# A change to a kernel

A Trainium2 kernel in raw Bass. Each change is traced through the code before it is run; then its result is given, and at the end why.

## The inputs

From the reference program:

~~~python
kernel_name = 'mk_sandwich_d1_jaxref_r4_9863d5'
~~~

The reference program's inputs, by name, type and shape:

~~~text
L0_attn_hidden_states: float32 [2, 2048, 1024]
L0_attn_w_qkv: float32 [1536, 1024]
L0_attn_b_qkv: float32 [1536]
L0_attn_w_dense: float32 [1024, 1024]
L0_attn_b_dense: float32 [1024]
L0_ffn_W_base: float32 [1024, 1024]
L0_ffn_b_base: float32 [1024]
L0_ffn_W_router: float32 [8, 1024]
L0_ffn_A: float32 [8, 16, 1024]
L0_ffn_B: float32 [8, 1024, 16]
~~~

## The kernel

This version passes the check below. Parts that the changes do not touch are left out, as marked.

~~~python
from contextlib import ExitStack
import numpy as np
import concourse.bass as bass
from concourse import mybir
F32 = mybir.dt.float32
F32R = mybir.dt.float32r
BF16 = mybir.dt.bfloat16
ALU = mybir.AluOpType
ACT = mybir.ActivationFunctionType
AX = mybir.AxisListType
P = 128
BATCH, SEQ, HID = 2, 2048, 1024
HEADS, GROUPS = 32, 8
HD = HID // HEADS
QPG = HEADS // GROUPS
EXPERTS, RANK = 8, 16
ER = EXPERTS * RANK
KC = HID // P
TG = 512
NTG = BATCH * SEQ // TG
TPG = TG // P
UPB = SEQ // TG
QK_TILES = GROUPS + GROUPS * HD // P
BLOCK, LOCAL, VERT = 64, 16, 8
BPT = P // BLOCK
LT = LOCAL // BPT
# ... lines 27 to 29 left out
CREDIT = 16
def max_segments(tile):
    end = (tile + 1) * P
    if tile < LT:
        start, pieces = 0, []
        while end - start > 0:
            width = (end - start) % 512 or 512
            pieces.append((start, width))
            start += width
        return pieces
    start = (tile - LT) * P + BLOCK
    return [(start, BLOCK)] + [(start + BLOCK + i * 512, 512) for i in range(2)]
# ... lines 42 to 45 left out
def steps_of(unit):
    first = unit * TPG
    last = first + TPG - 1
    steps = []
    for key in range(0, last + 1):
# ... lines 51 to 53 left out
        mid = max(full - first + 1, 0) * P if full >= lo else start
        end = mid
        if first <= key + LT <= last:
            end = mid + (P if edge_is_vertical(key + LT) else BLOCK)
        if (BPT * key + 2) % VERT == 0 and has_vertical(last) and key + LT < last:
            end = TG
        if end > start:
            steps.append((key, start, mid, end))
    steps.sort(key=lambda s: (s[0] != first, s[0]))
    assert steps[0][1] == 0 and steps[0][2] == TG
    return steps
def project(nc, x, w_qk, b_qk, w_v, b_v, rope, ident, q_hi, q_lo, k_hi, k_lo, v_out):
    with ExitStack() as ctx:
        sb = lambda name, shape, dt=F32: ctx.enter_context(nc.sbuf_tensor(name, shape, dt))
        ps = lambda name: ctx.enter_context(nc.psum_tensor(name, [P, 512], F32))
        sem = lambda name: ctx.enter_context(nc.semaphore(name))
# ... lines 70 to 126 left out
        def loop_groups(eng, body):
# ... lines 128 to 130 left out
            for j in range(2):
                body(NTG - 2 + j, j, j == 1)
        block = ctx.enter_context(nc.Block())
        @block.sync
        def _(sp):
            for i in range(2):
                sp.sem_inc(qk_stored[i], CREDIT * 4)
                sp.sem_inc(v_stored[i], CREDIT)
# ... lines 139 to 150 left out
            def body(n, j, last):
                if not last:
                    sp.dma_start(cos_sin[1 - j][:], rope[bass.ds(n + 1, 1)].rearrange("o p a s -> (o p) a s")
                                 ).then_inc(rope_in[1 - j], 16)
                for r in range(QK_TILES):
                    m = n * QK_TILES + r
                    sp.wait_ge(lo_done, m + 1 + CREDIT)
                    for part, (dq, dk) in ((hi, (q_hi, k_hi)), (lo, (q_lo, k_lo))):
                        if r < GROUPS:
                            dst = dq[bass.ds(n * GROUPS + r, 1)].rearrange("o p s -> (o p) s")
                        else:
                            dst = dk[bass.ds(n * 2 + (r - GROUPS), 1)].rearrange("o p s -> (o p) s")
                        sp.dma_start(dst.bitcast(F32), part[r % 2][:].bitcast(F32)
                                     ).then_inc(qk_stored[r % 2], 16)
                    if r in MOVE_AT and not last and not (isinstance(n, int) and n + 2 > LAST):
                        t = MOVE_AT.index(r)
                        sp.wait_ge(xn_done, (n + 1) * TPG + t + 1)
                        sp.dma_start(xin[:, t, :], x_tile(n + 2, t)).then_inc(x_in[t], 16)
                for t in range(TPG):
                    sp.wait_ge(v_done, n * TPG + t + 1 + CREDIT)
                    sp.dma_start(v_out[bass.ds((n * TPG + t) * P, P), :], v_sb[t % 2][:]
                                 ).then_inc(v_stored[t % 2], 16)
            loop_groups(sp, body)
# ... lines 174 to 177 left out
        def _(pool):
            pool.sem_inc(sin_done, CREDIT)
            pool.memset(minus_half[:], -0.5).then_inc(rstd_done, 1)
            def group_rstd(n):
                pool.wait_ge(eps_done, n + 1)
                if isinstance(n, int) and n == 0:
# ... lines 184 to 186 left out
            def body(n, j, last):
                pool.wait_ge(rope_in[j], table_loads(n, j))
                if not last:
                    group_rstd(n + 1)
                for r in range(QK_TILES):
                    m = n * QK_TILES + r
                    pool.wait_ge(swap_done, m + 1)
                    pool.wait_ge(turned_done, m - 1 + CREDIT)
                    pool.tensor_tensor(with_sin[r % 2][:], swapped[r % 2][:], cos_sin[j][:, 1, :],
                                       ALU.mult).then_inc(sin_done, 1)
            loop_groups(pool, body)
        @block.scalar
        def _(act):
            act.sem_inc(raw_done, CREDIT)
            act.sem_inc(xt_done, CREDIT)
            def move(n, t, buf):
                for half in range(2):
                    act.wait_ge(tr_done, (n * TPG + t) * 2 + half + 1)
                    act.activation(x_t[buf][:, half * 4:half * 4 + 4, t * P:(t + 1) * P],
                                   ps_t[half][:].rearrange("p (k s) -> p k s", k=4),
                                   ACT.Copy).then_inc(xt_done, 1)
# ... lines 208 to 210 left out
            def body(n, j, last):
                def split_hi(r):
                    m = n * QK_TILES + r
                    act.wait_ge(turned_done, m + 1 + CREDIT)
                    act.wait_ge(qk_stored[r % 2], (n * (QK_TILES // 2) + r // 2) * 32 + CREDIT * 4)
                    act.activation(hi[r % 2][:], turned[r % 2][:], ACT.Copy,
                                   scale=SM_SCALE if r < GROUPS else 1.0).then_inc(hi_done, 1)
                for r in range(QK_TILES + 2):
                    if r < QK_TILES:
                        m = n * QK_TILES + r
                        act.wait_ge(qk_done, m + 1)
                        act.wait_ge(cos_done, m - 1 + CREDIT)
                        act.activation(raw[r % 2][:], ps_qk[(j * QK_TILES + r) % 4][:], ACT.Identity,
                                       bias=bqk[:, r:r + 1]).then_inc(raw_done, 1)
                    if r >= 2:
                        split_hi(r - 2)
                    if r in MOVE_AT and not last:
                        move(n + 1, MOVE_AT.index(r), 1 - j)
            loop_groups(act, body)
        @block.vector
        def _(dve):
            dve.sem_inc(turned_done, CREDIT)
            dve.sem_inc(lo_done, CREDIT)
            dve.sem_inc(cos_done, CREDIT)
            dve.sem_inc(v_done, CREDIT)
            def group_stats(n):
                for t in range(TPG):
                    dve.wait_ge(x_in[t], (n + 1) * 16)
                    for half in range(2):
                        last = dve.bn_stats(stats[:, t, half, :], xin[:, t, half * 512:(half + 1) * 512])
                    last.then_inc(stats_done, 1)
                for t in range(TPG):
                    dve.wait_ge(stats_done, n * TPG + t + 1)
                    dve.sem_inc(passed, 1)
                    last = dve.bn_aggr(mean_var[:, t, :], stats[:, t].rearrange("p a b -> p (a b)"))
                last.then_inc(aggr_done, 1)
                dve.wait_ge(aggr_done, n + 1)
                dve.tensor_scalar(var_eps[:], mean_var[:, :, 1], EPS, None, ALU.add).then_inc(eps_done, 1)
            def normalise(n, t):
                if t == 0:
                    dve.wait_ge(rstd_done, n + 2)
                if not (isinstance(n, int) and n == 0 and t < 2):
# ... lines 253 to 259 left out
            def body(n, j, last):
                dve.wait_ge(rope_in[j], table_loads(n, j))
                if not last:
                    group_stats(n + 1)
                for r in range(QK_TILES + 3):
                    if r < QK_TILES:
# ... lines 266 to 268 left out
                        dve.sem_inc(passed, 1)
# ... lines 270 to 274 left out
                    if r >= 3:
                        q = r - 3
                        dve.wait_ge(hi_done, n * QK_TILES + q + 1)
                        dve.scalar_tensor_tensor(lo[q % 2][:], turned[q % 2][:],
                                                 SM_SCALE if q < GROUPS else 1.0,
# ... lines 280 to 288 left out
                    if r in NORM_AT and not last:
                        normalise(n + 1, NORM_AT.index(r))
                for t in range(TPG):
                    dve.wait_ge(vps_done, n * TPG + t + 1)
                    dve.wait_ge(v_stored[t % 2], (n * 2 + t // 2) * 16 + CREDIT)
                    dve.tensor_tensor(v_sb[t % 2][:], ps_v[t % 2][:, 0:GROUPS * HD], bv[:],
                                      ALU.add).then_inc(v_done, 1)
            loop_groups(dve, body)
        @block.tensor
        def _(pe):
            def transposes(n, t):
                pe.wait_ge(xn_done, n * TPG + t + 1)
                for half in range(2):
                    pe.wait_ge(xt_done, (n * TPG + t - 1) * 2 + half + 1 + CREDIT)
                    for c in range(4):
                        k = half * 4 + c
                        last = pe.transpose(ps_t[half][:, c * P:(c + 1) * P],
                                            xn[t % 2][:, k * P:(k + 1) * P], idn[:])
                    last.then_inc(tr_done, 1)
# ... lines 308 to 312 left out
            def body(n, j, last):
                pe.wait_ge(xt_done, (n + 1) * TPG * 2 + CREDIT)
                for r in range(QK_TILES):
                    m = n * QK_TILES + r
                    pe.wait_ge(raw_done, m - 3 + CREDIT)
                    for k in range(KC):
                        mm = pe.matmul(ps_qk[(j * QK_TILES + r) % 4][:], wqk[:, k, r * P:(r + 1) * P],
                                       x_t[j][:, k, :], start=(k == 0), stop=(k == KC - 1))
                    mm.then_inc(qk_done, 1)
                    if r in MOVE_AT and not last:
                        transposes(n + 1, MOVE_AT.index(r))
                for t in range(TPG):
                    pe.wait_ge(v_done, n * TPG + t - 1 + CREDIT)
                    for k in range(KC):
                        mm = pe.matmul(ps_v[t % 2][:, 0:GROUPS * HD], x_t[j][:, k, t * P:(t + 1) * P],
                                       wv[:, k, :], start=(k == 0), stop=(k == KC - 1))
                    mm.then_inc(vps_done, 1)
            loop_groups(pe, body)
def attend(nc, masks, ident, q_hi, q_lo, k_hi, k_lo, v_in, o_out, sum_out, finish_weights):
    STEPS = [steps_of(u) for u in range(UPB)]
    NS = [len(s) for s in STEPS]
    CHUNKS = [[(tl, h, c) for h in range(QPG) for tl in range(TPG)
               for c in range(len(max_segments(u * TPG + tl)))] for u in range(UPB)]
    NCH = [len(c) for c in CHUNKS]
    UNITS = 2 * UPB
    step0 = [sum(NS[w % UPB] for w in range(u)) for u in range(UNITS + 1)]
    chunk0 = [sum(NCH[w % UPB] for w in range(u)) for u in range(UNITS + 1)]
    fixes = [[s for s in STEPS[u] if s[0] >= u * TPG or s[3] > s[2]] for u in range(UPB)]
# ... lines 341 to 347 stand in the diff
        sem = lambda name: ctx.enter_context(nc.semaphore(name))
        kp = [sb(f"kp{i}", [P, SEQ], F32R) for i in range(2)]
        qp = [sb(f"qp{i}", [P, QPG, TG], F32R) for i in range(4)]
        v1 = [sb(f"v1_{i}", [P, SEQ // P, 2 * HD]) for i in range(2)]
        probs = [[sb(f"probs{i}_{h}", [P, TG]) for h in range(QPG)] for i in range(2)]
        part_max = sb("part_max", [P, QPG * TPG, 3])
        neg_max = [sb(f"neg_max{i}", [P, QPG * TPG]) for i in range(2)]
        max_row = [sb(f"max_row{i}", [QPG * TPG, P], F32R) for i in range(2)]
        o_sb = [sb(f"o_sb{i}", [P, 2, TG]) for i in range(2)]
        idn = sb("idn_a", [P, P])
        idn_bf = sb("idn_bf", [P, P], BF16)
        mask_f = sb("mask_f", [P, P + BLOCK])
        mask_bf = sb("mask_bf", [P, P + BLOCK], BF16)
        ps_max = [ps(f"ps_max{i}") for i in range(2)]
        ps_s = [ps(f"ps_s{h}") for h in range(QPG)]
        ps_o = [ps(f"ps_o{i}") for i in range(2)]
        passed = sem("passed_a")
        consts_in = sem("consts_in_a")
        consts_bf = sem("consts_bf")
        ones_set = sem("ones_set")
# ... lines 368 to 374 stand in the diff
        rowt_done = sem("rowt_done")
        row_done = sem("row_done")
        scores_done = sem("scores_done")
        exp_done = sem("exp_done")
        fix_done = sem("fix_done")
        pv_done = sem("pv_done")
        o_done = sem("o_done")
# ... lines 382 to 395 stand in the diff
                             .rearrange("n o d s -> (o d) n s").bitcast(F32)
                             ).then_inc(k_in[j], 16)
# ... lines 398 to 473 stand in the diff
                            continue
                        for h in range(QPG):
                            pool.wait_ge(exp_done, (n * BODY_STEPS + step) * QPG + h + 1)
                            pool.sem_inc(passed, 1)
                            p = probs[step % 2][h]
                            if key >= (u % UPB) * TPG:
                                pool.affine_select(out=p[:, start:start + P], in_=p[:, start:start + P],
                                                   compare_op=ALU.is_ge, fill=0.0, base=0,
                                                   pattern=[[1, P]], channel_multiplier=-1
                                                   ).then_inc(fix_done, 1)
                            else:
                                pool.affine_select(out=p[:, mid:end], in_=p[:, mid:end],
# ... lines 486 to 492 stand in the diff
            act.sem_inc(o_done, CREDIT)
# ... lines 494 to 532 stand in the diff
            dve.sem_inc(reduced, CREDIT)
            dve.sem_inc(neg_done, CREDIT)
            dve.wait_ge(consts_in, 32)
            dve.tensor_copy(idn_bf[:], idn[:]).then_inc(consts_bf, 1)
# ... lines 537 to 567 stand in the diff
                start, width = segs[seg]
# ... lines 569 to 576 stand in the diff
                if seg == 0 and has_vertical(tile):
                    vert = (VERT - 1) * BLOCK
                    step = start - vert
                    rhs = k[0:3 * HD, vert:vert + 2 * step].rearrange("p (a b) -> p a b", a=2)[:, :, 0:BLOCK]
                    mm = pe.matmul(bank[:, 0:2 * BLOCK], lhs, rhs, start=True, stop=not edge)
                    at = BLOCK
                else:
                    mm = pe.matmul(bank[:, 0:width], lhs, k[0:3 * HD, start:start + width],
                                   start=True, stop=not (edge or diag))
                    at = 0
                if edge:
                    mm = pe.matmul(bank[:, at:at + BLOCK], idn_bf[:], mask_bf[:, P:P + BLOCK],
                                   start=False, stop=True)
                if diag:
# ... lines 591 to 676 stand in the diff
        sb = lambda name, shape, dt=F32: ctx.enter_context(nc.sbuf_tensor(name, shape, dt))
        ps = lambda name, width=512: ctx.enter_context(nc.psum_tensor(name, [P, width], F32))
        sem = lambda name: ctx.enter_context(nc.semaphore(name))
        two = lambda name, shape: [sb(f"{name}{i}", shape) for i in range(2)]
        idn = sb("idn_f", [P, P])
        bd, bb = sb("bd", [P, HID]), sb("bb", [P, HID])
        rev = sb("rev", [P, EXPERTS])
        minus_half = sb("minus_half_f", [P, 1])
        ctx_t, inv, xt = two("ctx_t", [P, KC, P]), two("inv", [P, KC, P]), two("x_res", [P, HID])
        a_sb, y_sb, x1 = two("a_sb", [P, HID]), two("y_sb", [P, HID]), two("x1_", [P, HID])
        xn2, x2_t = two("xn2_", [P, HID]), two("x2_t", [P, KC, P])
        f_sb, z_sb, out_sb = two("f_sb", [P, HID]), two("z_sb", [P, HID]), two("out_sb", [P, HID])
        stats = [two(f"stats{k}_", [P, 2, 6]) for k in range(3)]
        mean_var = [two(f"mean_var{k}_", [P, 2]) for k in range(3)]
        var_eps = [two(f"var_eps{k}_", [P, 1]) for k in range(3)]
        rstd = [two(f"rstd{k}_", [P, 1]) for k in range(3)]
        shift = [two(f"shift{k}_", [P, 1]) for k in range(3)]
        logits, top, first, second = (two(f"{k}_", [P, EXPERTS]) for k in ("logits", "top", "first", "second"))
        score, best = two("score", [P, EXPERTS]), two("best", [P, 1])
        gap, expo, half, w1, w2 = (two(f"{k}_", [P, 1]) for k in ("gap", "expo", "half", "w1", "w2"))
# ... lines 697 to 734 left out
        def loop_tiles(eng, body):
            with eng.Fori(0, NTG - 1) as n:
                for t in range(TPG):
                    body(n, t, NT)
            for t in range(TPG):
                body(NTG - 1, t, TPG - 1 - t)
        block = ctx.enter_context(nc.Block())
        @block.sync
        def _(sp):
# ... lines 744 to 754 left out
            def load(n, t):
                n, t = n + t // TPG, t % TPG
                i = t % 2
                cols = slice(t * P, (t + 1) * P)
                sp.dma_start(ctx_t[i][:], o_in[bass.ds(n * GROUPS, GROUPS), :, cols].rearrange("g p s -> p g s")
                             ).then_inc(o_loaded[i], 16)
                for h in range(QPG):
                    sp.dma_start(inv[i][h * HD:(h + 1) * HD],
                                 inv_dram[bass.ds(n * GROUPS, GROUPS), h, cols].partition_broadcast(HD)
# ... lines 764 to 767 left out
            def body(n, t, rest):
                if rest >= 2:
                    sp.wait_ge(dense_done, n * TPG + t + 1)
                    sp.wait_ge(x1_done, n * TPG + t + 1)
                    load(n, t + 2)
                sp.wait_ge(out_done, n * TPG + t + 1 + CREDIT)
                sp.dma_start(out[bass.ds((n * TPG + t) * P, P), :], out_sb[t % 2][:]
                             ).then_inc(out_stored[t % 2], 16)
            loop_tiles(sp, body)
# ... lines 777 to 779 left out
        def _(pool):
            for i in range(2):
                pool.sem_inc(out_stored[i], CREDIT * 2)
# ... lines 783 to 791 left out
            def body(n, t, rest):
                if rest >= 1:
                    root(0, n, t + 1)
                    root(1, n, t + 1)
                root(2, n, t)
                pool.wait_ge(z_done, n * TPG + t + 1 + CREDIT)
                pool.wait_ge(out_stored[t % 2], (n * 2 + t // 2) * 16 + CREDIT * 2)
                pool.tensor_tensor(out_sb[t % 2][:], z_sb[t % 2][:], x1[t % 2][:], ALU.add
                                   ).then_inc(out_done, 1)
            loop_tiles(pool, body)
        @block.scalar
        def _(act):
            act.sem_inc(x2_moved, CREDIT)
            act.sem_inc(hwt_done, CREDIT)
            def affine(k, src, dst, n, t, done):
                n, i = n + t // TPG, t % 2
                act.wait_ge(shift_done[k], n * TPG + t % TPG + 1)
                act.activation(dst[i][:], src[i][:], ACT.Identity, bias=shift[k][i][:],
                               scale=rstd[k][i][:]).then_inc(done, 1)
            affine(0, a_sb, y_sb, 0, 0, y_done)
            def body(n, t, rest):
                i = t % 2
                for half_ in range(2):
                    act.wait_ge(x2_turned, (n * TPG + t) * 2 + half_ + 1)
                    act.activation(x2_t[i][:, half_ * 4:half_ * 4 + 4, :],
                                   ps_x[half_][:].rearrange("p (k s) -> p k s", k=4), ACT.Copy
                                   ).then_inc(x2_moved, 1)
                act.wait_ge(gap_done, n * TPG + t + 1)
                act.activation(expo[i][:], gap[i][:], ACT.Exp).then_inc(expo_done, 1)
                act.wait_ge(hwt_turned, n * TPG + t + 1)
                act.activation(hw_t[i][:], ps_h[:, 0:P], ACT.Copy).then_inc(hwt_done, 1)
                if rest >= 1:
                    affine(0, a_sb, y_sb, n, t + 1, y_done)
                act.wait_ge(out_done, n * TPG + t - 1 + CREDIT)
                affine(2, f_sb, z_sb, n, t, z_done)
            loop_tiles(act, body)
        @block.vector
        def _(dve):
            dve.sem_inc(a_done, CREDIT)
            dve.sem_inc(f_done, CREDIT)
            dve.sem_inc(out_done, CREDIT)
            count = [0]
            def link(ins, n):
                ins.then_inc(chain if n is not None else chain_first, 1)
                count[0] += 1
                if n is None:
# ... lines 838 to 840 left out
            def norm_stats(k, src, i, n):
                dve.bn_stats(stats[k][i][:, 0, :], src[:, 0:512])
                link(dve.bn_stats(stats[k][i][:, 1, :], src[:, 512:1024]), n)
                dve.sem_inc(passed, 1)
# ... lines 845 to 876 left out
            def router(n, t):
# ... lines 878 to 880 left out
                dve.sem_inc(passed, 1)
                link(dve.max(top[i][:], logits[i][:]), n)
                def one_hot(dst, values, value):
                    link(dve.scalar_tensor_tensor(score[i][:], values, value, rev[:],
                                                  op0=ALU.is_equal, op1=ALU.mult), n)
                    link(dve.reduce_max(best[i][:], score[i][:], AX.X), n)
# ... lines 887 to 913 left out
            dve.sem_inc(z_done, CREDIT)
# ... lines 915 to 921 left out
            def body(n, t, rest):
                if t == 0:
                    count[0] = 0
                router(n, t)
                if rest >= 1:
                    evacuate_dense(n, t + 1)
                if rest >= 2:
                    divide(n, t + 2)
                if rest >= 1:
                    attention_norms(n, t + 1, n)
                ffn_norm(n, t)
                assert t < TPG - 1 or rest == 0 or count[0] == LINKS_PER_BODY, count
            loop_tiles(dve, body)
        @block.tensor
        def _(pe):
            def dense(n, t):
# ... lines 938 to 941 left out
                for half_ in range(2):
                    for k in range(KC):
                        mm = pe.matmul(ps_d[:, half_ * 512:(half_ + 1) * 512], ctx_t[i][:, k, :],
                                       w_dense[:, k, half_ * 512:(half_ + 1) * 512],
                                       start=(k == 0), stop=(k == KC - 1))
                mm.then_inc(dense_done, 1)
            pe.wait_ge(consts_in, 64)
            dense(0, 0)
            def body(n, t, rest):
# ... lines 951 to 954 left out
                for half_ in range(2):
                    pe.wait_ge(x2_moved, (tile - 1) * 2 + half_ + 1 + CREDIT)
                    for c in range(4):
                        k = half_ * 4 + c
                        mm = pe.transpose(ps_x[half_][:, c * P:(c + 1) * P],
                                          xn2[i][:, k * P:(k + 1) * P], idn[:])
                    mm.then_inc(x2_turned, 1)
                pe.wait_ge(x2_moved, tile * 2 + 2 + CREDIT)
                for k in range(KC):
                    mm = pe.matmul(ps_ra[:, 0:EXPERTS + ER], x2_t[i][:, k, :], w_ra[:, k, :],
                                   start=(k == 0), stop=(k == KC - 1))
                mm.then_inc(ra_done, 1)
# ... lines 967 to 975 left out
                for half_ in range(2):
                    mm = pe.matmul(ps_f[:, half_ * 512:(half_ + 1) * 512], hw_t[i][:],
                                   b_lora[:, half_ * 512:(half_ + 1) * 512], start=False, stop=True)
                mm.then_inc(ffn_done, 1)
            loop_tiles(pe, body)
def build(nc, x, w_qk, b_qk, w_v, b_v, w_dense, b_dense, w_base, b_base, w_ra, b_lora, rope, ident,
# ... lines 982 to 991 left out
    with ExitStack() as ctx:
        sb = lambda name, shape: ctx.enter_context(nc.sbuf_tensor(name, shape, F32))
# ... lines 994 to 1048 left out
~~~

## The check

Each version is built for the chip and then run in the instruction-level simulator with its race detector on. The run must end, and the outputs must be finite and agree with the reference within bounds. A version can fail by a data race, a semaphore race, a deadlock, NaN or inf, wrong values, a read of memory that it has not written, or a refusal by the build. The simulator fills memory that was never written with NaN and refuses most reads of bytes that still belong to an earlier tile.

## Change 1, to the kernel above

~~~diff
--- before.py
+++ after.py
@@ -341,7 +341,7 @@
     fix0 = [sum(len(fixes[w % UPB]) * QPG for w in range(u)) for u in range(UNITS + 1)]
     BODY_STEPS, BODY_CHUNKS, BODY_FIXES = step0[-1], chunk0[-1], fix0[-1]
     assert BODY_STEPS % 2 == 0 and all(n % 2 == 0 for n in NCH)
-    BODIES = GROUPS // 2
+    BODIES = BATCH * GROUPS // 2
     with ExitStack() as ctx:
         sb = lambda name, shape, dt=F32: ctx.enter_context(nc.sbuf_tensor(name, shape, dt))
         ps = lambda name: ctx.enter_context(nc.psum_tensor(name, [P, 512], F32))
@@ -368,7 +368,7 @@
         q_in = [sem(f"q_in{i}") for i in range(4)]
         k_in = [sem(f"k_in{i}") for i in range(2)]
         v_in_s = [sem(f"v_in{i}") for i in range(2)]
-        row_in = sem("row_in")
+        row_in = [sem(f"row_in{i}") for i in range(2)]
         chunk_done = sem("chunk_done")
         reduced = sem("reduced")
         neg_done = sem("neg_done")
@@ -382,14 +382,20 @@
         o_stored = [sem(f"o_stored{i}") for i in range(2)]
         weights3_in = sem("weights3_in")
         block = ctx.enter_context(nc.Block())
-        def load_q(sp, b, g, u):
-            buf = u % 4
+        def body_groups(n):
+            b = n >> 2
+            if not isinstance(n, int):
+                b.max_val = BATCH - 1
+            return b, (n & 3) * 2
+        def load_q(sp, n, u):
+            b, g = body_groups(n)
             blk = (b * UPB + u % UPB) * GROUPS + g + u // UPB
             for part, src in ((0, q_hi), (1, q_hi), (2, q_lo)):
-                sp.dma_start(qp[buf][part * HD:(part + 1) * HD].bitcast(F32),
+                sp.dma_start(qp[u % 4][part * HD:(part + 1) * HD].bitcast(F32),
                              src[bass.ds(blk, 1)].rearrange("o (h d) s -> (o d) h s", h=QPG).bitcast(F32)
-                             ).then_inc(q_in[buf], 16)
-        def load_kv(sp, b, g, j):
+                             ).then_inc(q_in[u % 4], 16)
+        def load_kv(sp, n, j):
+            b, g = body_groups(n)
             for part, src in ((0, k_hi), (1, k_lo), (2, k_hi)):
                 sp.dma_start(kp[j][part * HD:(part + 1) * HD].rearrange("d (n s) -> d n s", n=UPB).bitcast(F32),
                              src.rearrange("(n g) d s -> n g d s", g=GROUPS)[bass.ds(b * UPB, UPB), bass.ds(g + j, 1)]
@@ -398,76 +404,88 @@
             sp.dma_start(v1[j][:, :, 0:HD],
                          v_in[bass.ds(b * SEQ, SEQ), bass.ds((g + j) * HD, HD)].rearrange("(t p) d -> p t d", p=P)
                          ).then_inc(v_in_s[j], 16)
-        def row_step(u):
-            return NS[u % UPB] - 2
-        def chunks_by(u):
-            total, steps = NCH[(u + 1) % UPB], max(row_step(u) - 1, 1)
-            return [total * (s + 1) // steps - total * s // steps if s < steps else 0
-                    for s in range(NS[u % UPB])]
+        EARLY = 4
+        HEAD = EARLY + 12
+        STREAM = [[(2, EARLY, HEAD)], [(1, HEAD, NCH[2])], [(1, 0, NCH[3])],
+                  [(1, 0, NCH[0]), (2, 0, NCH[1]), (3, 0, EARLY)]]
+        ROWS = [[], [(1, NCH[2] - HEAD)], [(1, NCH[3])],
+                [(1, NCH[0] + EARLY), (2, NCH[0] + NCH[1] + EARLY)]]
+        def plan_of(v):
+            stream = [(ahead, c) for ahead, a, z in STREAM[v] for c in range(a, z)]
+            steps = NS[v] if not ROWS[v] else NS[v] - 2
+            weight = [end - start for _, start, _, end in STEPS[v][:steps]]
+            rows, done, slots = {}, 0, []
+            left = list(ROWS[v])
+            for s in range(NS[v]):
+                if left and s < NS[v] - 1 and done >= left[0][1] and s not in rows:
+                    rows[s] = left.pop(0)[0]
+                upto = len(stream) * sum(weight[:s + 1]) // sum(weight)
+                take = stream[done:upto - upto % 2]
+                done += len(take)
+                slots.append([take[i * len(take) // 4:(i + 1) * len(take) // 4] for i in range(4)])
+            assert done == len(stream) and not left, (v, done, left)
+            return slots, rows
+        PLANS = [plan_of(v) for v in range(UPB)]
         def bank_width(tile, seg):
             width = max_segments(tile)[seg][1]
             return width + BLOCK if seg == 0 and has_vertical(tile) else width
-        def loop_bodies(eng, before, body):
-            with eng.Fori(0, BATCH) as b:
-                before(b)
-                with eng.Fori(0, BODIES - 1) as i:
-                    body(b, i, b * BODIES + i, False)
-                body(b, BODIES - 1, b * BODIES + (BODIES - 1), True)
+        def first_chunk(u):
+            return u // UNITS * BODY_CHUNKS + chunk0[u % UNITS]
+        def loop_bodies(eng, body):
+            with eng.Fori(0, BODIES - 1) as n:
+                body(n, False)
+            body(BODIES - 1, True)
         @block.sync
         def _(sp):
-            sp.sem_inc(row_in, CREDIT * 2)
             for i in range(2):
+                sp.sem_inc(row_in[i], CREDIT)
                 sp.sem_inc(o_stored[i], CREDIT)
             sp.dma_start(idn[:], ident).then_inc(consts_in, 16)
             sp.dma_start(mask_f[:], masks).then_inc(consts_in, 16)
             def put_row(u, n):
-                sp.wait_ge(row_done, n + 1 + CREDIT)
+                sp.wait_ge(row_done, n * UNITS + u + 1 + CREDIT)
                 sp.dma_start(qp[u % 4][3 * HD:3 * HD + 1].bitcast(F32), max_row[u % 2][:].bitcast(F32)
-                             ).then_inc(row_in, 16)
-            def before(b):
-                sp.wait_ge(pv_done, b * (BODIES * BODY_STEPS) + CREDIT)
-                load_kv(sp, b, 0, 0)
-                for u in range(3):
-                    load_q(sp, b, 0, u)
-                load_kv(sp, b, 0, 1)
-                put_row(0, b * (BODIES * UNITS))
-            def body(b, i, n, last):
-                g = i * 2
-                for u in range(UNITS):
-                    if not (last and u + 3 >= UNITS):
-                        sp.wait_ge(scores_done, (n * BODY_STEPS + step0[u]) * QPG + CREDIT)
-                        if u + 3 < UNITS:
-                            load_q(sp, b, g, u + 3)
-                        else:
-                            load_q(sp, b, g + 2, u + 3 - UNITS)
-                    if u == UPB and not last:
-                        sp.wait_ge(pv_done, n * BODY_STEPS + step0[UPB] + CREDIT)
-                        load_kv(sp, b, g + 2, 0)
-                    if u > 0:
-                        store_o(b, g, n, u - 1)
-                    if not (last and u + 1 == UNITS):
-                        put_row((u + 1) % UNITS, n * UNITS + u + 1)
-                store_o(b, g, n, UNITS - 1)
-                if not last:
-                    load_kv(sp, b, g + 2, 1)
-            def store_o(b, g, n, u):
-                sp.wait_ge(o_done, n * UNITS + u + 1 + CREDIT)
+                             ).then_inc(row_in[u % 2], 16)
+            def store_o(n, u):
+                sp.wait_ge(o_done, (n * UNITS + u + 1) * 2 + CREDIT)
+                b, g = body_groups(n)
                 blk = (b * UPB + u % UPB) * GROUPS + g + u // UPB
                 for hh in range(2):
                     for dst, first, size in ((o_out, 0, HD), (sum_out, HD, 1)):
                         sp.dma_start(dst[bass.ds(blk, 1)].rearrange("o (i h d) s -> h (o d) i s", i=2, h=2)[hh],
                                      o_sb[u % 2][hh * 2 * HD + first:hh * 2 * HD + first + size]
                                      ).then_inc(o_stored[u % 2], 16)
-            loop_bodies(sp, before, body)
+            load_kv(sp, 0, 0)
+            for u in range(3):
+                load_q(sp, 0, u)
+            load_kv(sp, 0, 1)
+            put_row(0, 0)
+            put_row(1, 0)
+            def body(n, last):
+                for u in range(UNITS):
+                    if not (last and u + 3 >= UNITS):
+                        sp.wait_ge(scores_done, (n * BODY_STEPS + step0[u]) * QPG + CREDIT)
+                        load_q(sp, n + (u + 3) // UNITS, (u + 3) % UNITS)
+                    if u == UPB and not last:
+                        sp.wait_ge(pv_done, n * BODY_STEPS + step0[UPB] + CREDIT)
+                        load_kv(sp, n + 1, 0)
+                    if u > 0:
+                        store_o(n, u - 1)
+                    if not (last and u + 1 == UNITS):
+                        for ahead, _ in ROWS[u % UPB]:
+                            put_row(u + ahead, n)
+                store_o(n, UNITS - 1)
+                if not last:
+                    load_kv(sp, n + 1, 1)
+            loop_bodies(sp, body)
             for i in range(2):
-                sp.wait_ge(o_stored[i], CREDIT + BATCH * BODIES * UNITS // 2 * 64)
+                sp.wait_ge(o_stored[i], CREDIT + BODIES * UNITS // 2 * 64)
         @block.gpsimd
         def _(pool):
             for j in range(2):
                 pool.memset(v1[j][:, :, HD:2 * HD], 1.0).then_inc(ones_set, 1)
-            def body(b, i, n, last):
+            def body(n, last):
                 for u in range(UNITS):
-                    f = 0
                     for s, (key, start, mid, end) in enumerate(STEPS[u % UPB]):
                         step = step0[u] + s
                         if (key, start, mid, end) not in fixes[u % UPB]:
@@ -486,7 +504,7 @@
                                                    compare_op=ALU.is_ge, fill=0.0, base=-BLOCK,
                                                    pattern=[[0, end - mid]], channel_multiplier=1
                                                    ).then_inc(fix_done, 1)
-            loop_bodies(pool, lambda b: None, body)
+            loop_bodies(pool, body)
         @block.scalar
         def _(act):
             act.sem_inc(row_done, CREDIT)
@@ -494,39 +512,33 @@
             for dst, src in finish_weights:
                 act.dma_start(dst, src).then_inc(weights3_in, 16)
             def row(u, n):
-                act.wait_ge(rowt_done, n + 1)
-                act.wait_ge(row_in, (n - 1) * 16 + CREDIT * 2)
+                act.wait_ge(rowt_done, n * UNITS + u + 1)
+                act.wait_ge(row_in[u % 2], (n * (UNITS // 2) + u // 2) * 16 + CREDIT)
                 act.activation(max_row[u % 2][:], ps_max[0][0:QPG * TPG, 0:P], ACT.Copy
                                ).then_inc(row_done, 1)
             def out(u, n):
-                act.wait_ge(pv_done, step_end(u, n) + CREDIT)
-                act.wait_ge(o_stored[u % 2], out_loads(u, n) + CREDIT)
+                act.wait_ge(pv_done, n * BODY_STEPS + step0[u + 1] + CREDIT)
+                act.wait_ge(o_stored[u % 2], (n * (UNITS // 2) + u // 2) * 64 + CREDIT)
                 for i in range(2):
-                    last = act.activation(o_sb[u % 2][:, i, :], ps_o[i][:], ACT.Copy)
-                last.then_inc(o_done, 1)
-            def step_end(u, n):
-                return n * BODY_STEPS + step0[u + 1]
-            def out_loads(u, n):
-                return (n * (UNITS // 2) + u // 2) * 64
-            def before(b):
-                row(0, b * (BODIES * UNITS))
-            def body(b, i, n, last):
+                    act.activation(o_sb[u % 2][:, i, :], ps_o[i][:], ACT.Copy).then_inc(o_done, 1)
+            row(0, 0)
+            row(1, 0)
+            def body(n, last):
                 for u in range(UNITS):
-                    steps = STEPS[u % UPB]
-                    row_at = row_step(u)
-                    for s, (key, start, mid, end) in enumerate(steps):
+                    final = last and u + 1 == UNITS
+                    for s, (key, start, mid, end) in enumerate(STEPS[u % UPB]):
                         step = step0[u] + s
                         act.wait_ge(pv_done, n * BODY_STEPS + step - 1 + CREDIT)
                         for h in range(QPG):
                             act.wait_ge(scores_done, (n * BODY_STEPS + step) * QPG + h + 1 + CREDIT)
                             act.activation(probs[step % 2][h][:, start:end], ps_s[h][:, start:end],
                                            ACT.Exp).then_inc(exp_done, 1)
+                            if h == 0 and s - 1 in PLANS[u % UPB][1] and not final:
+                                row(u + PLANS[u % UPB][1][s - 1], n)
                         if s == 0 and u > 0:
                             out(u - 1, n)
-                        if s == row_at and not (last and u + 1 == UNITS):
-                            row((u + 1) % UNITS, n * UNITS + u + 1)
                 out(UNITS - 1, n)
-            loop_bodies(act, before, body)
+            loop_bodies(act, body)
             act.wait_ge(weights3_in, 16 * len(finish_weights))
         @block.vector
         def _(dve):
@@ -537,31 +549,36 @@
             dve.tensor_copy(mask_bf[:], mask_f[:]).then_inc(consts_bf, 1)
             for j in range(2):
                 dve.memset(kp[j][3 * HD:3 * HD + 1, :].bitcast(F32), 1.0).then_inc(ones_set, 1)
-            def maxima(u, unit_n, chunk_n):
-                dve.wait_ge(neg_done, unit_n + CREDIT)
-                for c, (tl, h, seg) in enumerate(CHUNKS[u % UPB]):
+            def maxima(u, n, a, z):
+                if a == 0:
+                    dve.wait_ge(neg_done, n * UNITS + u + CREDIT)
+                chunk_n = n * BODY_CHUNKS + first_chunk(u)
+                for c in range(a, z):
+                    tl, h, seg = CHUNKS[u % UPB][c]
                     width = bank_width((u % UPB) * TPG + tl, seg)
                     dve.wait_ge(chunk_done, chunk_n + c + 1)
-                    last = dve.reduce_max(part_max[:, h * TPG + tl, seg:seg + 1],
-                                          ps_max[c % 2][:, 0:width], AX.X)
-                    last.then_inc(reduced, 1)
-                n_seg = len(max_segments((u % UPB) * TPG))
-                dve.wait_ge(reduced, chunk_n + NCH[u % UPB] + CREDIT)
-                dve.wait_ge(row_done, unit_n - 1 + CREDIT)
-                dve.tensor_reduce(neg_max[u % 2][:], part_max[:, :, 0:n_seg], AX.X, ALU.max,
-                                  negate=True).then_inc(neg_done, 1)
-            def before(b):
-                maxima(0, b * (BODIES * UNITS), b * (BODIES * BODY_CHUNKS))
-            def body(b, i, n, last):
+                    dve.reduce_max(part_max[:, h * TPG + tl, seg:seg + 1], ps_max[c % 2][:, 0:width],
+                                   AX.X).then_inc(reduced, 1)
+                if z == NCH[u % UPB]:
+                    n_seg = len(max_segments((u % UPB) * TPG))
+                    dve.wait_ge(reduced, chunk_n + z + CREDIT)
+                    dve.wait_ge(row_done, n * UNITS + u - 1 + CREDIT)
+                    dve.tensor_reduce(neg_max[u % 2][:], part_max[:, :, 0:n_seg], AX.X, ALU.max,
+                                      negate=True).then_inc(neg_done, 1)
+            maxima(0, 0, 0, NCH[0])
+            maxima(1, 0, 0, NCH[1])
+            maxima(2, 0, 0, EARLY)
+            def body(n, last):
                 for u in range(UNITS):
                     if not (last and u + 1 == UNITS):
-                        maxima((u + 1) % UNITS, n * UNITS + u + 1, n * BODY_CHUNKS + chunk0[u + 1])
-            loop_bodies(dve, before, body)
+                        for ahead, a, z in STREAM[u % UPB]:
+                            maxima(u + ahead, n, a, z)
+            loop_bodies(dve, body)
         @block.tensor
         def _(pe):
             pe.sem_inc(scores_done, CREDIT)
             pe.sem_inc(pv_done, CREDIT)
-            def chunk(u, c, unit_n, chunk_n):
+            def chunk(u, c, n, row_unit=None):
                 tl, h, seg = CHUNKS[u % UPB][c]
                 tile = (u % UPB) * TPG + tl
                 segs = max_segments(tile)
@@ -569,8 +586,12 @@
                 k = kp[(u // UPB) % 2]
                 bank = ps_max[c % 2]
                 if c == 0:
-                    pe.wait_ge(row_done, unit_n + CREDIT)
-                pe.wait_ge(reduced, chunk_n + c - 1 + CREDIT)
+                    pe.wait_ge(q_in[u % 4], n * 96 + (u // 4 + 1) * 48)
+                    if u % UPB == 0:
+                        pe.wait_ge(k_in[(u // UPB) % 2], n * 48 + (u // UNITS + 1) * 48)
+                if row_unit is not None:
+                    pe.wait_ge(row_done, n * UNITS + row_unit + 1 + CREDIT)
+                pe.wait_ge(reduced, n * BODY_CHUNKS + first_chunk(u) + c - 1 + CREDIT)
                 diag = seg == len(segs) - 1
                 edge = tile >= LT and seg == 0 and not edge_is_vertical(tile)
                 lhs = qp[u % 4][0:3 * HD, h, tl * P:(tl + 1) * P]
@@ -591,86 +612,81 @@
                     mm = pe.matmul(bank[:, width - P:width], idn_bf[:], mask_bf[:, 0:P],
                                    start=False, stop=True)
                 mm.then_inc(chunk_done, 1)
-            def turn_row(u, unit_n):
-                pe.wait_ge(neg_done, unit_n + 1 + CREDIT)
+            def turn_row(u, n, chunks):
+                pe.wait_ge(neg_done, n * UNITS + u + 1 + CREDIT)
+                pe.wait_ge(reduced, n * BODY_CHUNKS + chunks - 1 + CREDIT)
                 pe.transpose(ps_max[0][0:QPG * TPG, 0:P], neg_max[u % 2][:], idn[:]
                              ).then_inc(rowt_done, 1)
-            def scores(u, s, n):
+            def scores(u, s, h, n):
                 key, start, mid, end = STEPS[u % UPB][s]
-                k = kp[(u // UPB) % 2]
-                for h in range(QPG):
-                    pe.wait_ge(exp_done, exp_count(u, s, n) + h)
-                    pe.matmul(ps_s[h][:, start:end], k[0:3 * HD + 1, key * P:(key + 1) * P],
-                              qp[u % 4][0:3 * HD + 1, h, start:end], start=True, stop=True
-                              ).then_inc(scores_done, 1)
-            def exp_count(u, s, n):
-                return (n * BODY_STEPS + step0[u] + s - 1) * QPG + 1
-            def context(u, s, n):
+                j, step = (u // UPB) % 2, u // UNITS * BODY_STEPS + step0[u % UNITS] + s
+                if s == 0:
+                    pe.wait_ge(row_in[u % 2], (n * (UNITS // 2) + u // 2 + 1) * 16 + CREDIT)
+                if step > 0:
+                    pe.wait_ge(exp_done, (n * BODY_STEPS + step - 1) * QPG + h + 1)
+                pe.matmul(ps_s[h][:, start:end], kp[j][0:3 * HD + 1, key * P:(key + 1) * P],
+                          qp[u % 4][0:3 * HD + 1, h, start:end], start=True, stop=True
+                          ).then_inc(scores_done, 1)
+            def context(u, s, h, n):
                 key, start, mid, end = STEPS[u % UPB][s]
                 if (key, start, mid, end) in fixes[u % UPB]:
-                    order = [x for x in STEPS[u % UPB][:s] if x in fixes[u % UPB]]
-                    pe.wait_ge(fix_done, n * BODY_FIXES + fix0[u] + (len(order) + 1) * QPG)
-                pe.wait_ge(exp_done, (n * BODY_STEPS + step0[u] + s + 1) * QPG)
-                for h in range(QPG):
-                    rows = slice((h % 2) * 2 * HD, (h % 2 + 1) * 2 * HD)
-                    mm = pe.matmul(ps_o[h // 2][rows, start:end], v1[(u // UPB) % 2][:, key, :],
-                                   probs[(step0[u] + s) % 2][h][:, start:end],
-                                   start=(s == 0), stop=(s == NS[u % UPB] - 1), skip_group_check=True,
-                                   tile_position=(0, (h % 2) * 2 * HD))
-                mm.then_inc(pv_done, 1)
+                    before = len([x for x in STEPS[u % UPB][:s] if x in fixes[u % UPB]])
+                    pe.wait_ge(fix_done, n * BODY_FIXES + fix0[u] + before * QPG + h + 1)
+                pe.wait_ge(exp_done, (n * BODY_STEPS + step0[u] + s) * QPG + h + 1)
+                if s == 0:
+                    if u % UPB == 0:
+                        pe.wait_ge(v_in_s[u // UPB], n * 16 + 16)
+                    pe.wait_ge(o_done, (n * UNITS + u - 1) * 2 + h // 2 + 1 + CREDIT)
+                rows = slice((h % 2) * 2 * HD, (h % 2 + 1) * 2 * HD)
+                mm = pe.matmul(ps_o[h // 2][rows, start:end], v1[(u // UPB) % 2][:, key, :],
+                               probs[(step0[u] + s) % 2][h][:, start:end],
+                               start=(s == 0), stop=(s == NS[u % UPB] - 1), skip_group_check=True,
+                               tile_position=(0, (h % 2) * 2 * HD))
+                if h == QPG - 1:
+                    mm.then_inc(pv_done, 1)
             pe.wait_ge(consts_bf, 2)
             pe.wait_ge(ones_set, 4)
-            def before(b):
-                pe.wait_ge(k_in[0], b * (BODIES * 48) + 48)
-                pe.wait_ge(q_in[0], b * (BODIES * 96) + 48)
-                for c in range(NCH[0]):
-                    chunk(0, c, b * (BODIES * UNITS), b * (BODIES * BODY_CHUNKS))
-                turn_row(0, b * (BODIES * UNITS))
-                pe.wait_ge(row_in, b * (BODIES * UNITS * 16) + 16 + CREDIT * 2)
-                pe.wait_ge(v_in_s[0], b * (BODIES * 16) + 16)
-                scores_first(b)
-            def scores_first(b):
-                key, start, mid, end = STEPS[0][0]
-                for h in range(QPG):
-                    pe.wait_ge(pv_done, b * (BODIES * BODY_STEPS) + CREDIT)
-                    pe.matmul(ps_s[h][:, start:end], kp[0][0:3 * HD + 1, key * P:(key + 1) * P],
-                              qp[0][0:3 * HD + 1, h, start:end], start=True, stop=True
-                              ).then_inc(scores_done, 1)
-            def body(b, i, n, last):
+            for c in range(NCH[0]):
+                chunk(0, c, 0)
+            for c in range(NCH[1]):
+                if c == EARLY:
+                    turn_row(0, 0, first_chunk(1) + c)
+                chunk(1, c, 0, 0 if c == EARLY else None)
+            for c in range(EARLY):
+                chunk(2, c, 0)
+            turn_row(1, 0, first_chunk(2) + EARLY)
+            for h in range(QPG):
+                scores(0, 0, h, 0)
+            def body(n, last):
+                row_unit = 1
                 for u in range(UNITS):
                     final = last and u + 1 == UNITS
-                    plan = chunks_by(u)
-                    c = 0
-                    if not final:
-                        w = (u + 1) % UNITS
-                        body_of = n + (u + 1) // UNITS
-                        pe.wait_ge(q_in[w % 4], body_of * 96 + (w // 4 + 1) * 48)
-                        if w == UPB or w == 0:
-                            pe.wait_ge(k_in[w // UPB], body_of * 48 + 48)
-                            pe.wait_ge(v_in_s[w // UPB], body_of * 16 + 16)
+                    slots, rows = PLANS[u % UPB]
                     for s in range(NS[u % UPB]):
-                        if s + 1 < NS[u % UPB]:
-                            scores(u, s + 1, n)
-                        elif not final:
-                            pe.wait_ge(row_in, (n * UNITS + u + 2) * 16 + CREDIT * 2)
-                            scores((u + 1) % UNITS, 0, n) if u + 1 < UNITS else scores_next(n)
-                        if not final:
-                            for _ in range(plan[s]):
-                                chunk(w, c, n * UNITS + u + 1, n * BODY_CHUNKS + chunk0[u + 1])
-                                c += 1
-                            if s == row_step(u):
-                                turn_row(w, n * UNITS + u + 1)
-                        if s == 0:
-                            pe.wait_ge(o_done, n * UNITS + u + CREDIT)
-                        context(u, s, n)
-            def scores_next(n):
-                key, start, mid, end = STEPS[0][0]
-                for h in range(QPG):
-                    pe.wait_ge(exp_done, ((n + 1) * BODY_STEPS - 1) * QPG + 1 + h)
-                    pe.matmul(ps_s[h][:, start:end], kp[0][0:3 * HD + 1, key * P:(key + 1) * P],
-                              qp[0][0:3 * HD + 1, h, start:end], start=True, stop=True
-                              ).then_inc(scores_done, 1)
-            loop_bodies(pe, before, body)
+                        for slot in range(4):
+                            for h in (slot // 2 * 2, slot // 2 * 2 + 1):
+                                if slot % 2:
+                                    context(u, s, h, n)
+                                elif s + 1 < NS[u % UPB]:
+                                    scores(u, s + 1, h, n)
+                                elif not final:
+                                    scores(u + 1, 0, h, n)
+                            if final:
+                                continue
+                            if slot == 0 and s in rows:
+                                row_unit = u + rows[s]
+                                ahead, c = next(x for sl in plan_after(u, s) for x in sl)
+                                turn_row(row_unit, n, first_chunk(u + ahead) + c)
+                            for ahead, c in slots[s][slot]:
+                                chunk(u + ahead, c, n, row_unit)
+                                row_unit = None
+            def plan_after(u, s):
+                for later in range(UPB):
+                    for step, slots in enumerate(PLANS[(u + later) % UPB][0]):
+                        if later or step >= s:
+                            for slot in slots:
+                                yield [(later + ahead, c) for ahead, c in slot]
+            loop_bodies(pe, body)
 def finish(nc, weights, x, b_dense, b_base, rev_index, ident, o_in, sum_in, inv_dram, out):
     w_dense, w_base, w_ra, b_lora = weights
     with ExitStack() as ctx:
~~~

### Trace

1. The diff in order.
- `BODIES` becomes 8; `row_in` becomes two semaphores.
- `body_groups`, `load_q`, `load_kv`: DRAM indices from a flat `n`.
- `STREAM`, `ROWS`, `plan_of`, `first_chunk`: when maxima chunks and row transposes are issued.
- `loop_bodies`: one loop, last body peeled.
- SP: `put_row`, `store_o`, prologue. Pool: signature only. ACT: `row`, `out`, `o_done` twice per unit.
- DVE: partial `maxima`. PE: `chunk`, `turn_row`, per-head `scores` and `context`; banks ps_max, ps_s, ps_o.

2. Chunk counts. Tiles 0..3 have one segment, 4..7 two, later ones three, so NCH = 16, 32, 48, 48 and BODY_CHUNKS = 288. The prologue issues 16+32+4 = 52. STREAM gives 12, 32, 48, 52 = 144 per half body. Body n starts at unit 2 chunk 4, index 288n+52, which `first_chunk(2)+4` equals. DVE has the same ranges, so chunk_done and reduced agree.

3. Does `plan_of` assert? Row thresholds are 32, 48, 20 and 52. With rows, weights cover NS-2 steps, so the whole stream is taken before step NS-2, and NS-2 < NS-1 admits the last row. In v=3 the threshold 20 is reached several steps earlier, so the two rows get distinct steps. All totals are even, hence `upto - upto % 2` loses nothing at the end. NS[0]=4 and NS[1]=8; the later values need left-out lines, but these relations do not depend on the exact count.

4. Can a transpose land on a bank 0 that DVE still reads? Each take is even, so the next chunk at a turn is even and belongs in ps_max[0]. `turn_row` waits reduced >= next-1+CREDIT, which means the last bank 0 chunk is reduced. For the second turn of u=7, `plan_after` moves to the next unit and yields ahead 3, c=4: first_chunk(10)+4 = 288+48+4. That is the right next index.

5. Can the next chunk overwrite the row before ACT copies it? `row_unit` is carried to the first following chunk, which waits row_done >= 8n+row_unit+1+CREDIT. Prologue: chunk(1,4) waits for row 0. Row 1 is carried by `row_unit = 1` at the start of each body; at u=7 the row turned last is 9, the next body's unit 1. Values meet: 8n+10 equals 8(n+1)+2.

6. Does the PE wait for row_done deadlock with ACT? At turn step s, PE has issued scores (s+1, h=0,1), then the transpose, then chunks. ACT performs the row after the exp of (s+1, h=0). That exp needs pv through step s-1, already issued, and scores h=0, already issued. ACT needs nothing behind the blocked chunk. The row also needs row_in of the row two earlier: row 9 needs put_row(7), in SP trip 6; row 8 needs put_row(6), in trip 5. Both precede. Closed.

7. DVE: maxima(9) writes neg_max[1] after row_done >= 8n+8+CREDIT, so row 7 was transposed and copied. It does not need row 8, so the chunks of unit 9 before turn_row(8) cannot cycle. `a == 0` waits neg_done = 8n+u+CREDIT, so part_max was read by the previous reduce; the continuation (6,4,16) needs no new wait, as no reduce intervenes. The final reduce waits for all reduced increments, which covers the Vector read-after-write hazard the Trainium skill describes.

8. Query buffers. SP trip u waits scores_done through unit u-1, then loads u+3 over the buffer of u-1. Chunk(6,0) is issued in unit 3; its load is in trip 3, ahead of put_row(4) and put_row(5). Chunk(10,0) in unit 7 waits q_in[2] = 96n+144; units 2, 6 and 10 supply exactly that. put_row(9) writes partition 96 of qp[1], whose unit 5 scores were waited for in trip 6. Each q_in reload is held back until the old data has been used, so no mixed DMA completions can satisfy a wait.

9. Keys and values. kp[0] is reloaded in trip 4 after pv_done through unit 3; unit 3's own chunks were issued in unit 2. Chunk(8,0) waits k_in[0] = 48n+96, the count after that reload. kp[1] is reloaded after store_o(n,7), hence after all of unit 7's contexts, and chunk(4,0) waits 48n+48. v1 is covered at context step 0 by v_in_s = 16n+16 for both groups. The k wait inside `chunk` also precedes the scores on the same engine.

10. Row delivery. scores(u,0) waits row_in[u%2] = (4n+u//2+1)*16+CREDIT: unit 0 needs 32, unit 8 needs 16(4n+5)+16. One DMA per same-parity unit makes these exact, and ACT's wait before overwriting max_row is one DMA less. The next same-parity put waits for row_done, which follows ACT's wait, so split semaphores keep only one DMA in flight each. SP may stall on put_row(5) until late in unit 3, but q 7 is first needed in unit 6.

11. ps_o. `out` increments o_done after each bank. Context(u,0,h) waits 2(8n+u-1)+h//2+1+CREDIT; at n=0,u=0 this is 15 then 16, met by the credit. ACT reads ps_o[1] while PE writes ps_o[0], different banks. Heads h and h+1 use partitions 0-63 and 64-127, separate quadrants, so each start=True clears only its own bits, as the Trainium skill states. ACT's out needs exps of all four heads at step 0; their scores were issued at the end of the previous unit. out(7) comes before the next body's exps and needs only issued contexts. Its o_stored need is store_o(5), in trip 6.

12. probs and fixes. Context waits fix0 + before*4+h+1, matching Pool's one increment per head. pv_done is still raised at h=3; TensorE completes matmuls in order, so pv_done >= step-1 lets ACT reuse probs[step%2]. ps_s[h] is rewritten only after exp_done (step-1)*4+h+1. The removed `scores_next` is replaced with the same count at step = BODY_STEPS.

13. Last body. `final` skips chunks and turns on PE; ACT, DVE and SP skip the same ones. The closing o_stored wait is 8*8//2*64+CREDIT = 2064: four 16-increments per store, 32 stores per parity. Exact.

14. DRAM indices. n+1 reaches 7 at most in the loop, so b is at most 1, with g in 0..6; n=4 moves to batch 1. Whether the builder's expression type accepts shifts, masks and an assigned `max_val` does not show in the printed lines; nothing printed contradicts it.

15. Forecast: no fault is found in the counts. The riskiest new access is the transpose into ps_max[0] amid unit 9's chunks; the reduced wait in `turn_row` and the carried row_done wait close it. Residual risk is the builder's handling of the index expressions.

Verdict before the run: it passes the check (chance of passing: 85 in 100).

### Result

The version passed the check.

## Why change 1 passed

A near version failed with a semaphore race:

~~~text
SemaphoreRace: SP (I-3121) increments semaphore 143:row_in from 48 to 64 and is not ordered after PE (I-9933)'s wait for it >= 48, which can be met by SP (I-3119) (incremented it to 48) and also by this update: on hardware the wait may pass after either.
~~~

From that version to this one:

~~~diff
--- before.py
+++ after.py
@@ -369,5 +369,5 @@
         k_in = [sem(f"k_in{i}") for i in range(2)]
         v_in_s = [sem(f"v_in{i}") for i in range(2)]
-        row_in = sem("row_in")
+        row_in = [sem(f"row_in{i}") for i in range(2)]
         chunk_done = sem("chunk_done")
         reduced = sem("reduced")
@@ -438,6 +438,6 @@
         @block.sync
         def _(sp):
-            sp.sem_inc(row_in, CREDIT * 2)
             for i in range(2):
+                sp.sem_inc(row_in[i], CREDIT)
                 sp.sem_inc(o_stored[i], CREDIT)
             sp.dma_start(idn[:], ident).then_inc(consts_in, 16)
@@ -446,5 +446,5 @@
                 sp.wait_ge(row_done, n * UNITS + u + 1 + CREDIT)
                 sp.dma_start(qp[u % 4][3 * HD:3 * HD + 1].bitcast(F32), max_row[u % 2][:].bitcast(F32)
-                             ).then_inc(row_in, 16)
+                             ).then_inc(row_in[u % 2], 16)
             def store_o(n, u):
                 sp.wait_ge(o_done, (n * UNITS + u + 1) * 2 + CREDIT)
@@ -514,5 +514,5 @@
             def row(u, n):
                 act.wait_ge(rowt_done, n * UNITS + u + 1)
-                act.wait_ge(row_in, (n * UNITS + u - 1) * 16 + CREDIT * 2)
+                act.wait_ge(row_in[u % 2], (n * (UNITS // 2) + u // 2) * 16 + CREDIT)
                 act.activation(max_row[u % 2][:], ps_max[0][0:QPG * TPG, 0:P], ACT.Copy
                                ).then_inc(row_done, 1)
@@ -622,5 +622,5 @@
                 j, step = (u // UPB) % 2, u // UNITS * BODY_STEPS + step0[u % UNITS] + s
                 if s == 0:
-                    pe.wait_ge(row_in, (n * UNITS + u + 1) * 16 + CREDIT * 2)
+                    pe.wait_ge(row_in[u % 2], (n * (UNITS // 2) + u // 2 + 1) * 16 + CREDIT)
                 if step > 0:
                     pe.wait_ge(exp_done, (n * BODY_STEPS + step - 1) * QPG + h + 1)
~~~

The tightest place is the delivery of the max rows. The prologue now issues `put_row(0, 0)` and `put_row(1, 0)`. Row 1's transpose stands before PE's first `scores`, so nothing orders the second put after PE's wait there. Later `put_row` calls for units 4 and 5 follow each other in one trip.

In the near version both DMAs raised one `row_in`, which started at 32. Row 1's wait in `row` was 32, so it did not need put 0 to land. PE's wait for >= 48 could then be met by the increment to 48 or by the update that takes it from 48 to 64, as the message says.

With `row_in[u % 2]`, row 0 owns 16 to 32 on semaphore 0 and row 1 owns the same range on semaphore 1. PE waits for 32 on semaphore 0. The next put there is row 2. It needs `row_done`, hence row 2's transpose, which PE issues in unit 1, after its unit 0 wait. `row(2)` also waits for `row_in[0]` >= 32.

The rule behind the message: no increment that is ordered after neither a wait nor the increments that the wait counted may also meet that wait. The Trainium skill's DMA page supports it, since two DMAs in flight on one semaphore can mix their partial counts.

On a chip. No chip run of this version is shown, and a pass in the simulator leaves that open.

The trace in hindsight. The forecast was right. Step 10 decided it: the split semaphores with the exact counts, 32 for unit 0 and 16(4n+5)+16 for unit 8. It shows ACT's wait ordering puts of one parity, but leaves unsaid that PE's own wait precedes the next same-parity transpose; either order alone satisfies the race rule. Step 15 ranked the ps_max[0] transpose as riskiest, while the near run points to `row_in`. Step 3 rests partly on left-out lines of `steps_of`. The result settles the `max_val` and shift doubt of step 14, and the row spacing of step 3.

To carry over. When a pipeline change lets two DMAs on one semaphore be outstanding before the first one's consumer has waited, check that each wait value can be met only by its own DMA, and that the next increment is ordered after that wait or after the increments that the wait counts.
